# A change to a kernel

A Trainium2 kernel in Tile for eight cores. Each change is traced through the code before it is run; then its result is given, and at the end why.

## The reference

~~~python
import numpy as np
import jax
import jax.numpy as jnp
def _softmax(x, axis=-1):
    return jax.nn.softmax(x, axis=axis)
def _gelu(x):
    return jax.nn.gelu(x, approximate=True)
def _silu(x):
    return jax.nn.silu(x)
def _sigmoid(x):
    return jax.nn.sigmoid(x)
def _layernorm(x, axis=-1, eps=1e-05):
    m = jnp.mean(x, axis=axis, keepdims=True)
    v = jnp.var(x, axis=axis, keepdims=True)
    return (x - m) / jnp.sqrt(v + eps)
def _scatter_add(tgt, idx, src, axis=0):
    return tgt.at[idx].add(src)
def _segment_sum(src, seg, n):
    return jax.ops.segment_sum(src, seg, n)
kernel_name = 'mk_seq_preln_d1_jaxref_r4_a3904e'
def setup_float32(seed: int=0):
    np.random.seed(seed)
    _w = jnp.asarray
    def _L0_attn_setup():
        import jax, jax.numpy as jnp
        from jax import lax
        import numpy as np
        B, S, D = (4, 512, 256)
        D_INNER, D_STATE, D_CONV = (512, 16, 4)
        def silu(v):
            return v * jax.nn.sigmoid(v)
        key = jax.random.key(0)
        ks = jax.random.split(key, 7)
        return {'x': jax.random.normal(ks[0], (B, S, D), jnp.float32), 'w_in': jax.random.normal(ks[1], (D, 2 * D_INNER), jnp.float32) * 0.02, 'conv_w': jax.random.normal(ks[2], (D_INNER, 1, D_CONV), jnp.float32) * 0.1, 'conv_b': jax.random.normal(ks[3], (D_INNER,), jnp.float32) * 0.01, 'w_B': jax.random.normal(ks[4], (D_INNER, D_STATE), jnp.float32) * 0.02, 'w_C': jax.random.normal(ks[5], (D_STATE, D_INNER), jnp.float32) * 0.02, 'w_out': jax.random.normal(ks[6], (D_INNER, D), jnp.float32) * 0.02}
    _L0_attn_in = _L0_attn_setup()
    def _L0_ffn_setup():
        import jax, jax.numpy as jnp
        import numpy as np
        TOP_K = 2
        key = jax.random.key(0)
        ks = jax.random.split(key, 6)
        B, S, D, E = (8, 1024, 256, 8)
        s = 1.0 / np.sqrt(D)
        return {'x': jax.random.normal(ks[0], (B, S, D), dtype=jnp.float32), 'Wr': jax.random.normal(ks[1], (D, E), dtype=jnp.float32) * s, 'br': jnp.zeros((E,), dtype=jnp.float32), 'W1': jax.random.normal(ks[2], (E, D, D), dtype=jnp.float32) * s, 'b1': jnp.zeros((E, D), dtype=jnp.float32), 'W2': jax.random.normal(ks[3], (E, D, D), dtype=jnp.float32) * s, 'b2': jnp.zeros((E, D), dtype=jnp.float32)}
    _L0_ffn_in = _L0_ffn_setup()
    _d = {'L0_attn_x': _L0_attn_in['x'], 'L0_attn_w_in': _L0_attn_in['w_in'], 'L0_attn_conv_w': _L0_attn_in['conv_w'], 'L0_attn_conv_b': _L0_attn_in['conv_b'], 'L0_attn_w_B': _L0_attn_in['w_B'], 'L0_attn_w_C': _L0_attn_in['w_C'], 'L0_attn_w_out': _L0_attn_in['w_out'], 'L0_ffn_Wr': _L0_ffn_in['Wr'], 'L0_ffn_br': _L0_ffn_in['br'], 'L0_ffn_W1': _L0_ffn_in['W1'], 'L0_ffn_b1': _L0_ffn_in['b1'], 'L0_ffn_W2': _L0_ffn_in['W2'], 'L0_ffn_b2': _L0_ffn_in['b2']}
    _x0 = _d['L0_attn_x']
    _d['L0_attn_x'] = jax.random.normal(jax.random.fold_in(jax.random.key(0), 1), (8, 1024, 256), dtype=_x0.dtype)
    del _x0
    return _d
def reference_float32(L0_attn_x, L0_attn_w_in, L0_attn_conv_w, L0_attn_conv_b, L0_attn_w_B, L0_attn_w_C, L0_attn_w_out, L0_ffn_Wr, L0_ffn_br, L0_ffn_W1, L0_ffn_b1, L0_ffn_W2, L0_ffn_b2):
    def _L0_attn_ref(x, w_in, conv_w, conv_b, w_B, w_C, w_out):
        import jax, jax.numpy as jnp
        from jax import lax
        import numpy as np
        B, S, D = (4, 512, 256)
        D_INNER, D_STATE, D_CONV = (512, 16, 4)
        def silu(v):
            return v * jax.nn.sigmoid(v)
        d_inner = conv_w.shape[0]
        d_conv = conv_w.shape[2]
        xz = x @ w_in
        xp, z = jnp.split(xz, 2, axis=-1)
        xc = lax.conv_general_dilated(xp.transpose(0, 2, 1), conv_w, window_strides=(1,), padding=[(d_conv - 1, 0)], dimension_numbers=('NCH', 'OIH', 'NCH'), feature_group_count=d_inner)
        xc = (xc + conv_b[None, :, None]).transpose(0, 2, 1)
        xc = silu(xc)
        h0 = jnp.zeros((xc.shape[0], w_B.shape[1]), xc.dtype)
        def step(h, xt):
            h = h * 0.9 + 0.1 * (xt @ w_B)
            return (h, h @ w_C)
        _, ys = lax.scan(step, h0, xc.transpose(1, 0, 2))
        y = ys.transpose(1, 0, 2) * silu(z)
        return y @ w_out
    def _L0_ffn_ref(x, Wr, br, W1, b1, W2, b2):
        import jax, jax.numpy as jnp
        import numpy as np
        TOP_K = 2
        k = TOP_K
        scores0 = x[:, 0, :] @ Wr + br
        _, idx = jax.lax.top_k(scores0, k)
        W1g, b1g = (W1[idx], b1[idx])
        W2g, b2g = (W2[idx], b2[idx])
        h = jnp.einsum('bsd,bkde->bkse', x, W1g) + b1g[:, :, None, :]
        h = jax.nn.gelu(h, approximate=False)
        o = jnp.einsum('bkse,bkef->bksf', h, W2g) + b2g[:, :, None, :]
        return jnp.sum(o, axis=1) / k
    x = L0_attn_x
    x = x + _L0_attn_ref(_layernorm(x, axis=-1), L0_attn_w_in, L0_attn_conv_w, L0_attn_conv_b, L0_attn_w_B, L0_attn_w_C, L0_attn_w_out)
    x = x + _L0_ffn_ref(_layernorm(x, axis=-1), L0_ffn_Wr, L0_ffn_br, L0_ffn_W1, L0_ffn_b1, L0_ffn_W2, L0_ffn_b2)
    return x
_drawn_inputs = setup_float32
def setup_float32(seed=0):
    import zlib
    import numpy as np
    out = dict(_drawn_inputs(seed))
    spreads = {'L0_ffn_br': (0.0, 0.1), 'L0_ffn_b1': (0.0, 0.8), 'L0_ffn_b2': (0.0, 2.0)}
    factors = {'L0_attn_w_in': 8.0,
     'L0_attn_conv_w': 8.0,
     'L0_attn_conv_b': 8.0,
     'L0_attn_w_B': 8.0,
     'L0_attn_w_C': 8.0,
     'L0_attn_w_out': 8.0,
     'L0_ffn_Wr': 3.65,
     'L0_ffn_W1': 3.131,
     'L0_ffn_W2': 2.772}
    for name, (base, spread) in spreads.items():
        noise = np.random.default_rng([zlib.crc32(name.encode()), seed]).standard_normal(out[name].shape)
        drawn = base * np.exp(spread * noise) if base else spread * noise
        out[name] = jnp.asarray(drawn.astype(out[name].dtype))
    for name, factor in factors.items():
        out[name] = (out[name] * factor).astype(out[name].dtype)
    return out
def setup_inputs():
    return {k: jnp.asarray(v).astype(jnp.bfloat16) for k, v in setup_float32(0).items()}
def reference(**inputs):
    out = reference_float32(**{k: v.astype(jnp.float32) for k, v in inputs.items()})
    return jax.tree.map(lambda v: v.astype(jnp.bfloat16), out)
~~~

## The kernel

This version passes the check below.

~~~python
import numpy as np
import concourse.bass as bass
from concourse import mybir
from concourse.libnrt import (
    PhysicalAddress,
    get_dma_mask_from_physical,
    logical_to_physical_core_id,
)
F32 = mybir.dt.float32
BF = mybir.dt.bfloat16
U32 = mybir.dt.uint32
ALU = mybir.AluOpType
ACT = mybir.ActivationFunctionType
ENG = mybir.EngineType
S, D, DI, NS, NE = 1024, 256, 512, 16, 8
EPS = 1e-5
def input_shard_spec():
    return {"L0_attn_x": (("core_a", "core_b", "hbm"), None, None)}
def kernel(tc, ins, outs):
    nc = tc.nc
    x, w_in = ins["L0_attn_x"], ins["L0_attn_w_in"]
    conv_w, conv_b = ins["L0_attn_conv_w"], ins["L0_attn_conv_b"]
    w_B, w_C, w_out = ins["L0_attn_w_B"], ins["L0_attn_w_C"], ins["L0_attn_w_out"]
    Wr, br = ins["L0_ffn_Wr"], ins["L0_ffn_br"]
    W1, b1, W2, b2 = (ins["L0_ffn_" + n] for n in ("W1", "b1", "W2", "b2"))
    out = outs[0]
    ident_d = nc.inline_tensor(
        np.concatenate([np.eye(128), np.tile(np.eye(32), (4, 1))], axis=1).astype(np.float32),
        name="ident_tbl",
    )
    with (
        tc.tile_pool(name="const", bufs=1) as cp,
        tc.tile_pool(name="work", bufs=1) as wp,
        tc.tile_pool(name="small", bufs=2) as sp,
        tc.tile_pool(name="ps", bufs=8, space=bass.MemoryType.PSUM) as pp,
    ):
        def psum(dt=F32, n=512):
            return pp.tile([128, n], dt, name="ps", tag="ps")
        xs = [cp.tile([128, 2, D], BF, name=f"x{g}") for g in range(4)]
        xv = x[0].rearrange("(g p j) d -> g p j d", g=4, p=128)
        wi = cp.tile([128, 2, 2 * DI], BF, name="wi")
        wiv = w_in.rearrange("(k p) n -> p k n", p=128)
        nc.sync.dma_start(out=xs[0][:], in_=xv[0])
        nc.scalar.dma_start(out=xs[1][:], in_=xv[1])
        nc.sync.dma_start(out=wi[:, :, 0:DI], in_=wiv[:, :, 0:DI])
        nc.scalar.dma_start(out=wi[:, :, DI:], in_=wiv[:, :, DI:])
        nc.sync.dma_start(out=xs[2][:], in_=xv[2])
        nc.sync.dma_start(out=xs[3][:], in_=xv[3])
        ident_f = cp.tile([128, 160], F32, name="ident_f")
        nc.gpsimd.dma_start(out=ident_f[:], in_=ident_d[:])
        cw = cp.tile([128, 4, 4], BF, name="cw")
        nc.gpsimd.dma_start(out=cw[:], in_=conv_w.rearrange("(m p) o k -> p m (o k)", p=128))
        cb = cp.tile([128, 4], BF, name="cb")
        wB = cp.tile([128, 4, 32], BF, name="wB")
        nc.vector.memset(wB[:], 0.0)
        for m in range(4):
            ps_ = slice(32 * m, 32 * m + 32)
            nc.gpsimd.dma_start(
                out=cb[ps_, :],
                in_=conv_b[128 * m : 128 * m + 128].rearrange("(g i) -> i g", g=4),
                allow_slow_non_contiguous=True,
            )
            nc.gpsimd.dma_start(
                out=wB[ps_, :, 0:NS],
                in_=w_B[128 * m : 128 * m + 128, :].rearrange("(g i) s -> i g s", g=4),
            )
        wC = cp.tile([128, DI], BF, name="wC")
        nc.vector.memset(wC[:], 0.0)
        for q in range(4):
            nc.sync.dma_start(out=wC[32 * q : 32 * q + NS, :], in_=w_C[:, :])
        wo = cp.tile([128, 4, D], BF, name="wo")
        nc.sync.dma_start(out=wo[:], in_=w_out.rearrange("(m p) d -> p m d", p=128))
        wr = cp.tile([128, 2, NE], BF, name="wr")
        nc.sync.dma_start(out=wr[:], in_=Wr.rearrange("(k p) e -> p k e", p=128))
        brs = cp.tile([1, NE], BF, name="brs")
        nc.sync.dma_start(out=brs[:], in_=br[None, :])
        ident = cp.tile([128, 128], BF, name="ident")
        nc.vector.tensor_copy(ident[:], ident_f[:, 0:128])
        m32 = cp.tile([128, 32], BF, name="m32")
        nc.vector.tensor_copy(m32[:], ident_f[:, 128:160])
        cwf = cp.tile([128, 4, 4], F32, name="cwf")
        nc.vector.tensor_copy(cwf[:], cw[:])
        cbf = cp.tile([128, 4], F32, name="cbf")
        nc.vector.tensor_copy(cbf[:], cb[:])
        dg = cp.tile([128, 16, 32], BF, name="dg")
        for i in range(16):
            nc.vector.tensor_scalar(
                out=dg[:, i, :], in0=m32[:], scalar1=cwf[:, i // 4, i % 4 : i % 4 + 1],
                scalar2=None, op0=ALU.mult,
            )
        nhalf = cp.tile([128, 2], F32, name="nhalf")
        nc.vector.memset(nhalf[:], -0.5)
        decay = cp.tile([128, 512], F32, name="decay")
        nc.vector.memset(decay[:], 0.9)
        xnT = wp.tile([128, 2, S], BF, name="xnT")
        x1nT = wp.tile([128, 2, S], BF, name="x1nT")
        xpT = wp.tile([128, 4, S + 3], BF, name="xpT")
        nc.vector.memset(xpT[:, :, 0:3], 0.0)
        h = [wp.tile([128, 512], BF, name=f"h{i}") for i in range(2)]
        x1 = [wp.tile([128, 2, D], BF, name=f"x1_{g}") for g in range(4)]
        x1b = [wp.tile([128, 2, D], BF, name=f"x1b_{g}") for g in range(4)]
        w1s = wp.tile([128, 2, 2, D], BF, name="w1s")
        w2s = wp.tile([128, 2, 2, D], BF, name="w2s")
        b1s = wp.tile([128, 2, 2], BF, name="b1s")
        b2s = wp.tile([128, 2, D], BF, name="b2s")
        b2h = wp.tile([128, D], F32, name="b2h")
        mine = [wp.tile([128, 2, D], BF, name=f"mine{g}") for g in range(4)]
        recv = [wp.tile([128, 8, 2 * D], BF, name=f"recv{g}") for g in range(4)]
        def layernorm_T(src, dst, g):
            st = sp.tile([128, 2, 6], F32, name="st")
            mv = sp.tile([128, 2, 2], F32, name="mv")
            for j in range(2):
                nc.vector.bn_stats(out=st[:, j, :], in_=src[:, j, :])
            for j in range(2):
                nc.vector.bn_aggr(out=mv[:, j, :], in_=st[:, j, :])
            ve = sp.tile([128, 2], F32, name="ve")
            nc.vector.tensor_scalar(out=ve[:], in0=mv[:, :, 1], scalar1=EPS, scalar2=None, op0=ALU.add)
            rs = sp.tile([128, 2], F32, name="rs")
            nc.gpsimd.tensor_tensor(out=rs[:], in0=ve[:], in1=nhalf[:], op=ALU.pow)
            xn = sp.tile([128, 2, D], BF, name="xn")
            for j in range(2):
                nc.vector.tensor_scalar(
                    out=xn[:, j, :], in0=src[:, j, :], scalar1=mv[:, j, 0:1],
                    scalar2=rs[:, j : j + 1], op0=ALU.subtract, op1=ALU.mult,
                )
            pt = psum(BF, 1024)
            ptv = pt[:, 0:512].rearrange("p (k j c) -> p k j c", k=2, j=2)
            for j in range(2):
                for k in range(2):
                    nc.tensor.transpose(ptv[:, k, j, :], xn[:, j, 128 * k : 128 * k + 128], ident[:])
            for k in range(2):
                nc.vector.tensor_copy(
                    dst[:, k, 256 * g : 256 * g + 256].rearrange("p (c j) -> p c j", j=2),
                    ptv[:, k].rearrange("p j c -> p c j"),
                )
        def stage1(hf):
            for g in (2 * hf, 2 * hf + 1):
                layernorm_T(xs[g], xnT, g)
            t0 = 512 * hf
            sz = sp.tile([128, 4, 512], BF, name="sz")
            for m in range(4):
                ps = psum()
                for k in range(2):
                    nc.tensor.matmul(ps[:], wi[:, k, 128 * m : 128 * m + 128],
                                     xnT[:, k, t0 : t0 + 512], start=k == 0, stop=k == 1)
                nc.vector.tensor_copy(xpT[:, m, 3 + t0 : 3 + t0 + 512], ps[:])
            for m in range(4):
                ps = psum()
                for k in range(2):
                    nc.tensor.matmul(ps[:], wi[:, k, DI + 128 * m : DI + 128 * m + 128],
                                     xnT[:, k, t0 : t0 + 512], start=k == 0, stop=k == 1)
                nc.scalar.activation(sz[:, m, :], ps[:], ACT.Silu)
            cps = [psum() for _ in range(4)]
            for kk in range(4):
                for g in range(4):
                    for m in range(4):
                        r = slice(32 * g, 32 * g + 32)
                        nc.tensor.matmul(
                            cps[g][32 * m : 32 * m + 32, :], dg[r, 4 * m + kk, :],
                            xpT[r, m, t0 + kk : t0 + kk + 512], start=kk == 0, stop=kk == 3,
                        )
            xc = sp.tile([128, 4, 512], BF, name="xc")
            for g in range(4):
                nc.scalar.activation(xc[:, g, :], cps[g][:], ACT.Silu, bias=cbf[:, g : g + 1])
            ups = psum()
            for g in range(4):
                nc.tensor.matmul(ups[32 * g : 32 * g + 32, :], wB[:, g, :], xc[:, g, :], start=True, stop=True)
            nc.vector.tensor_tensor_scan(
                out=h[hf][:], data0=decay[:], data1=ups[:],
                initial=0.0 if hf == 0 else h[0][:, 511:512], op0=ALU.mult, op1=ALU.add,
            )
            yT = sp.tile([128, 4, 512], BF, name="yT")
            for m in range(4):
                ps = psum()
                nc.tensor.matmul(ps[:], wC[:, 128 * m : 128 * m + 128], h[hf][:], start=True, stop=True)
                nc.vector.scalar_tensor_tensor(
                    out=yT[:, m, :], in0=ps[:], scalar=0.1, in1=sz[:, m, :], op0=ALU.mult, op1=ALU.mult
                )
            for g in (2 * hf, 2 * hf + 1):
                ps = psum()
                for j in range(2):
                    for m in range(4):
                        yv = yT[:, m, 256 * (g % 2) : 256 * (g % 2) + 256].rearrange("p (c j) -> p j c", j=2)
                        nc.tensor.matmul(ps[:, 256 * j : 256 * j + 256], yv[:, j, :], wo[:, m, :],
                                         start=m == 0, stop=m == 3)
                nc.vector.tensor_tensor(
                    out=x1[g][:].rearrange("p j d -> p (j d)"), in0=ps[:],
                    in1=xs[g][:].rearrange("p j d -> p (j d)"), op=ALU.add,
                )
                layernorm_T(x1[g], x1nT, g)
        def route():
            ps = psum()
            for k in range(2):
                nc.tensor.matmul(ps[0:1, 0:NE], x1nT[:, k, 0:1], wr[:, k, :], start=k == 0, stop=k == 1)
            sc = sp.tile([1, NE], F32, name="sc")
            nc.vector.tensor_tensor(out=sc[:], in0=ps[0:1, 0:NE], in1=brs[:], op=ALU.add)
            mx = sp.tile([1, 8], F32, name="mx")
            ix = sp.tile([1, 8], U32, name="ix")
            nc.vector.max_with_indices(mx[:], ix[:], sc[:])
            for e in range(2):
                r = nc.sync.value_load(ix[0:1, e : e + 1], min_val=0, max_val=NE - 1)
                nc.sync.dma_start(out=w1s[:, e], in_=W1[bass.ds(r, 1)].rearrange("o (k p) n -> p (o k) n", p=128))
                nc.sync.dma_start(out=b1s[:, e], in_=b1[bass.ds(r, 1)].rearrange("o (m p) -> p (o m)", p=128),
                                  allow_slow_non_contiguous=True)
            for e in range(2):
                r = nc.gpsimd.value_load(ix[0:1, e : e + 1], min_val=0, max_val=NE - 1)
                nc.gpsimd.dma_start(out=w2s[:, e], in_=W2[bass.ds(r, 1)].rearrange("o (k p) n -> p (o k) n", p=128))
                nc.gpsimd.dma_start(out=b2s[:, e], in_=b2[bass.ds(r, 1)].to_broadcast([128, D]))
            nc.vector.tensor_tensor(out=b2h[:], in0=b2s[:, 0], in1=b2s[:, 1], op=ALU.add)
            nc.vector.tensor_scalar(out=b2h[:], in0=b2h[:], scalar1=0.5, scalar2=None, op0=ALU.mult)
        def stage2(hf, tcc):
            t0 = 512 * hf
            hT = sp.tile([128, 2, 2, 512], BF, name="hT")
            b1f = sp.tile([128, 2, 2], F32, name="b1f")
            nc.vector.tensor_copy(b1f[:], b1s[:])
            for e in range(2):
                for m in range(2):
                    ps = psum()
                    for k in range(2):
                        nc.tensor.matmul(ps[:], w1s[:, e, k, 128 * m : 128 * m + 128],
                                         x1nT[:, k, t0 : t0 + 512], start=k == 0, stop=k == 1)
                    nc.scalar.activation(hT[:, e, m, :], ps[:], ACT.Gelu, bias=b1f[:, e, m : m + 1])
            for g in (2 * hf, 2 * hf + 1):
                for j in range(2):
                    nc.gpsimd.tensor_tensor(out=x1b[g][:, j, :], in0=x1[g][:, j, :], in1=b2h[:], op=ALU.add)
                ps = psum()
                for j in range(2):
                    for e in range(2):
                        for k in range(2):
                            hv = hT[:, e, k, 256 * (g % 2) : 256 * (g % 2) + 256].rearrange("p (c j) -> p j c", j=2)
                            nc.tensor.matmul(ps[:, 256 * j : 256 * j + 256], hv[:, j, :], w2s[:, e, k, :],
                                             start=(e, k) == (0, 0), stop=(e, k) == (1, 1))
                nc.vector.scalar_tensor_tensor(
                    out=mine[g][:].rearrange("p j d -> p (j d)"), in0=ps[:], scalar=0.5,
                    in1=x1b[g][:].rearrange("p j d -> p (j d)"), op0=ALU.mult, op1=ALU.add,
                )
                send(g, tcc)
        ov = out.rearrange("b (g p j) d -> g p b (j d)", g=4, p=128)
        def send(g, tcc):
            mv_ = mine[g][:].rearrange("p j d -> p (j d)")
            for arm in tc.SwitchCoreId([ENG.Pool, ENG.SP], n=128):
                rank = arm.logical % 8
                root = logical_to_physical_core_id(arm.logical - rank, arm.node_id_4)
                pa = PhysicalAddress.from_phys(root, node_id=arm.pa.node_id)
                if rank:
                    tcc.remote_dma(
                        recv[g][:, rank, :], mv_, remote_sem=tcc.sems[g],
                        pid=pa.pnc, routing_id=pa.rid,
                        dma_engine_mask=get_dma_mask_from_physical(arm.pa.phys, root),
                    )
                else:
                    tcc.wait_entry_barrier(synchronizes=[])
                    total = 0
                    for r in range(1, 8):
                        src = logical_to_physical_core_id(arm.logical + r, arm.node_id_4)
                        total += get_dma_mask_from_physical(src, root).bit_count()
                    tcc.wait_inc(tcc.sems[g], total, acquire=[recv[g][:]])
                    nc.sync.dma_start(out=ov[g][:, 0, :], in_=mv_)
                    nc.sync.dma_start(out=ov[g][:, 1:8, :], in_=recv[g][:, 1:8, :])
        stage1(0)
        route()
        stage1(1)
        with tc.collective(replica_groups=[list(range(8))], shared_outs=[r[:] for r in recv], sems=4) as tcc:
            stage2(0, tcc)
            stage2(1, tcc)
~~~

## The check

Each version is built for the chip and then run in the instruction-level simulator with its race detector on. The run must end, and the outputs must be finite and agree with the reference within bounds. A version can fail by a data race, a semaphore race, a deadlock, NaN or inf, wrong values, a read of memory that it has not written, or a refusal by the build. The simulator fills memory that was never written with NaN and refuses most reads of bytes that still belong to an earlier tile. Tile gives a tile its slot at its first write; tiles of one tag take their slots in the order in which the code first writes them, while other ready work may be reordered; a deadlock over slots is found when the kernel is built.

## Change 1, to the kernel above

~~~diff
--- before.py
+++ after.py
@@ -1,4 +1,3 @@
-import numpy as np
 import concourse.bass as bass
 from concourse import mybir
 from concourse.libnrt import (
@@ -6,14 +5,19 @@
     get_dma_mask_from_physical,
     logical_to_physical_core_id,
 )
+from concourse.masks import make_identity
 F32 = mybir.dt.float32
+I32 = mybir.dt.int32
 BF = mybir.dt.bfloat16
 U32 = mybir.dt.uint32
 ALU = mybir.AluOpType
 ACT = mybir.ActivationFunctionType
+AX = mybir.AxisListType
 ENG = mybir.EngineType
 S, D, DI, NS, NE = 1024, 256, 512, 16, 8
 EPS = 1e-5
+RSQRT_SEED = 0x5F3759DF
+CHUNKS = [(0, 1), (2, 3)]
 def input_shard_spec():
     return {"L0_attn_x": (("core_a", "core_b", "hbm"), None, None)}
 def kernel(tc, ins, outs):
@@ -24,174 +28,234 @@
     Wr, br = ins["L0_ffn_Wr"], ins["L0_ffn_br"]
     W1, b1, W2, b2 = (ins["L0_ffn_" + n] for n in ("W1", "b1", "W2", "b2"))
     out = outs[0]
-    ident_d = nc.inline_tensor(
-        np.concatenate([np.eye(128), np.tile(np.eye(32), (4, 1))], axis=1).astype(np.float32),
-        name="ident_tbl",
-    )
+    chunk_of = {g: c for c, gs in enumerate(CHUNKS) for g in gs}
+    NC = len(CHUNKS)
+    width = [256 * len(gs) for gs in CHUNKS]
     with (
         tc.tile_pool(name="const", bufs=1) as cp,
-        tc.tile_pool(name="work", bufs=1) as wp,
-        tc.tile_pool(name="small", bufs=2) as sp,
+        tc.tile_pool(name="small", bufs=4) as sp,
         tc.tile_pool(name="ps", bufs=8, space=bass.MemoryType.PSUM) as pp,
     ):
         def psum(dt=F32, n=512):
             return pp.tile([128, n], dt, name="ps", tag="ps")
-        xs = [cp.tile([128, 2, D], BF, name=f"x{g}") for g in range(4)]
+        def ctile(shape, dt, name):
+            return cp.tile(shape, dt, name=name)
+        recv = [ctile([128, 8, 2 * D], BF, f"recv{g}") for g in range(4)]
+        xs = [ctile([128, 2, D], BF, f"x{g}") for g in range(4)]
+        wi = [ctile([128, 2, DI], BF, f"wi{i}") for i in range(2)]
+        cw = ctile([128, 4, 4], BF, "cw")
+        cb16 = ctile([16, 32], BF, "cb16")
+        wB = ctile([128, 4, 32], BF, "wB")
+        wC = ctile([128, DI], BF, "wC")
+        wo = ctile([128, 4, D], BF, "wo")
+        wr = ctile([128, 2, NE], BF, "wr")
+        brs = ctile([1, NE], BF, "brs")
+        ident = ctile([128, 128], BF, "ident")
+        m32 = ctile([128, 32], BF, "m32")
+        cbf = ctile([128, 4], F32, "cbf")
+        dg = ctile([128, 16, 32], BF, "dg")
+        nhalf = ctile([128, 2], F32, "nhalf")
+        decay = ctile([128, 512], F32, "decay")
+        warm = ctile([128, 512], BF, "warm")
+        ones = ctile([128, 128], BF, "ones")
+        xnT = [ctile([128, 2, w], BF, f"xnT{c}") for c, w in enumerate(width)]
+        x1nT = [ctile([128, 2, w], BF, f"x1nT{c}") for c, w in enumerate(width)]
+        xpT = [[ctile([128, w + 3], BF, f"xpT{c}_{m}") for m in range(4)] for c, w in enumerate(width)]
+        sz = [[ctile([128, w], BF, f"sz{c}_{m}") for m in range(4)] for c, w in enumerate(width)]
+        xc = [[ctile([128, w], BF, f"xc{c}_{m}") for m in range(4)] for c, w in enumerate(width)]
+        yT = [[ctile([128, 256], BF, f"yT{g}_{m}") for m in range(4)] for g in range(4)]
+        hT = [[ctile([128, w], BF, f"hT{c}_{i}") for i in range(4)] for c, w in enumerate(width)]
+        h = [ctile([128, w], BF, f"h{c}") for c, w in enumerate(width)]
+        x1 = [ctile([128, 2, D], BF, f"x1_{g}") for g in range(4)]
+        mine = [ctile([128, 2, D], BF, f"mine{g}") for g in range(4)]
+        w1s = [ctile([128, 2, D], BF, f"w1s{e}") for e in range(2)]
+        w2s = [ctile([128, 2, D], BF, f"w2s{e}") for e in range(2)]
+        b12 = ctile([128, 2 * D], BF, "b12")
+        b1f = ctile([128, 2, 2], F32, "b1f")
+        st = [ctile([128, 2, 6], F32, f"st{i}") for i in range(8)]
+        mv = [ctile([128, 2, 2], F32, f"mv{i}") for i in range(8)]
+        rs = [ctile([128, 2], F32, f"rs{i}") for i in range(8)]
+        xn = [ctile([128, 2, D], BF, f"xn{i}") for i in range(8)]
+        cps, sbank, ups = {}, {}, {}
         xv = x[0].rearrange("(g p j) d -> g p j d", g=4, p=128)
-        wi = cp.tile([128, 2, 2 * DI], BF, name="wi")
         wiv = w_in.rearrange("(k p) n -> p k n", p=128)
-        nc.sync.dma_start(out=xs[0][:], in_=xv[0])
-        nc.scalar.dma_start(out=xs[1][:], in_=xv[1])
-        nc.sync.dma_start(out=wi[:, :, 0:DI], in_=wiv[:, :, 0:DI])
-        nc.scalar.dma_start(out=wi[:, :, DI:], in_=wiv[:, :, DI:])
-        nc.sync.dma_start(out=xs[2][:], in_=xv[2])
-        nc.sync.dma_start(out=xs[3][:], in_=xv[3])
-        ident_f = cp.tile([128, 160], F32, name="ident_f")
-        nc.gpsimd.dma_start(out=ident_f[:], in_=ident_d[:])
-        cw = cp.tile([128, 4, 4], BF, name="cw")
-        nc.gpsimd.dma_start(out=cw[:], in_=conv_w.rearrange("(m p) o k -> p m (o k)", p=128))
-        cb = cp.tile([128, 4], BF, name="cb")
-        wB = cp.tile([128, 4, 32], BF, name="wB")
-        nc.vector.memset(wB[:], 0.0)
-        for m in range(4):
-            ps_ = slice(32 * m, 32 * m + 32)
-            nc.gpsimd.dma_start(
-                out=cb[ps_, :],
-                in_=conv_b[128 * m : 128 * m + 128].rearrange("(g i) -> i g", g=4),
-                allow_slow_non_contiguous=True,
+        def loads():
+            nc.sync.dma_start(out=xs[0][:], in_=xv[0])
+            nc.scalar.dma_start(out=xs[1][:], in_=xv[1])
+            nc.sync.dma_start(out=wi[0][:], in_=wiv[:, :, 0:DI])
+            nc.scalar.dma_start(out=wi[1][:], in_=wiv[:, :, DI:])
+            nc.sync.dma_start(out=cw[:], in_=conv_w.rearrange("(m p) o k -> p m (o k)", p=128))
+            nc.sync.dma_start(out=xs[2][:], in_=xv[2])
+            nc.sync.dma_start(out=xs[3][:], in_=xv[3])
+            nc.sync.dma_start(out=cb16[:], in_=conv_b.rearrange("(r i) -> r i", i=32))
+            for m in range(4):
+                nc.sync.dma_start(
+                    out=wB[32 * m : 32 * m + 32, :, 0:NS],
+                    in_=w_B[128 * m : 128 * m + 128, :].rearrange("(g i) s -> i g s", g=4),
+                )
+            for q in range(4):
+                nc.sync.dma_start(out=wC[32 * q : 32 * q + NS, :], in_=w_C[:, :])
+            nc.sync.dma_start(out=wo[:], in_=w_out.rearrange("(m p) d -> p m d", p=128))
+            nc.sync.dma_start(out=wr[:], in_=Wr.rearrange("(k p) e -> p k e", p=128))
+            nc.sync.dma_start(out=brs[:], in_=br[None, :])
+        def setup():
+            nc.vector.memset(warm[:], 0.0)
+            nc.vector.memset(wB[:], 0.0)
+            nc.vector.memset(nhalf[:], -0.5)
+            nc.vector.memset(wC[:], 0.0)
+            nc.vector.memset(decay[:], 0.9)
+            nc.vector.memset(ones[:], 1.0)
+            nc.vector.memset(b12[:], 0.0)
+            make_identity(nc, ident[:])
+            for m in range(4):
+                nc.vector.memset(xpT[0][m][:, 0:3], 0.0)
+            with nc.allow_low_precision("0/1 mask"):
+                nc.vector.tensor_reduce(
+                    out=m32[:], in_=ident[:].rearrange("p (q c) -> p c q", q=4), axis=AX.X, op=ALU.add
+                )
+        def warmup(n):
+            ps = psum()
+            for _ in range(n):
+                nc.tensor.matmul(ps[:], warm[:, 0:128], warm[:], start=True, stop=True)
+        def diag():
+            nc.gpsimd.tensor_tensor(
+                out=dg[:], in0=m32[:].unsqueeze(1).to_broadcast([128, 16, 32]),
+                in1=cw[:].rearrange("p m k -> p (m k)").unsqueeze(2).to_broadcast([128, 16, 32]),
+                op=ALU.mult,
             )
-            nc.gpsimd.dma_start(
-                out=wB[ps_, :, 0:NS],
-                in_=w_B[128 * m : 128 * m + 128, :].rearrange("(g i) s -> i g s", g=4),
-            )
-        wC = cp.tile([128, DI], BF, name="wC")
-        nc.vector.memset(wC[:], 0.0)
-        for q in range(4):
-            nc.sync.dma_start(out=wC[32 * q : 32 * q + NS, :], in_=w_C[:, :])
-        wo = cp.tile([128, 4, D], BF, name="wo")
-        nc.sync.dma_start(out=wo[:], in_=w_out.rearrange("(m p) d -> p m d", p=128))
-        wr = cp.tile([128, 2, NE], BF, name="wr")
-        nc.sync.dma_start(out=wr[:], in_=Wr.rearrange("(k p) e -> p k e", p=128))
-        brs = cp.tile([1, NE], BF, name="brs")
-        nc.sync.dma_start(out=brs[:], in_=br[None, :])
-        ident = cp.tile([128, 128], BF, name="ident")
-        nc.vector.tensor_copy(ident[:], ident_f[:, 0:128])
-        m32 = cp.tile([128, 32], BF, name="m32")
-        nc.vector.tensor_copy(m32[:], ident_f[:, 128:160])
-        cwf = cp.tile([128, 4, 4], F32, name="cwf")
-        nc.vector.tensor_copy(cwf[:], cw[:])
-        cbf = cp.tile([128, 4], F32, name="cbf")
-        nc.vector.tensor_copy(cbf[:], cb[:])
-        dg = cp.tile([128, 16, 32], BF, name="dg")
-        for i in range(16):
-            nc.vector.tensor_scalar(
-                out=dg[:, i, :], in0=m32[:], scalar1=cwf[:, i // 4, i % 4 : i % 4 + 1],
-                scalar2=None, op0=ALU.mult,
-            )
-        nhalf = cp.tile([128, 2], F32, name="nhalf")
-        nc.vector.memset(nhalf[:], -0.5)
-        decay = cp.tile([128, 512], F32, name="decay")
-        nc.vector.memset(decay[:], 0.9)
-        xnT = wp.tile([128, 2, S], BF, name="xnT")
-        x1nT = wp.tile([128, 2, S], BF, name="x1nT")
-        xpT = wp.tile([128, 4, S + 3], BF, name="xpT")
-        nc.vector.memset(xpT[:, :, 0:3], 0.0)
-        h = [wp.tile([128, 512], BF, name=f"h{i}") for i in range(2)]
-        x1 = [wp.tile([128, 2, D], BF, name=f"x1_{g}") for g in range(4)]
-        x1b = [wp.tile([128, 2, D], BF, name=f"x1b_{g}") for g in range(4)]
-        w1s = wp.tile([128, 2, 2, D], BF, name="w1s")
-        w2s = wp.tile([128, 2, 2, D], BF, name="w2s")
-        b1s = wp.tile([128, 2, 2], BF, name="b1s")
-        b2s = wp.tile([128, 2, D], BF, name="b2s")
-        b2h = wp.tile([128, D], F32, name="b2h")
-        mine = [wp.tile([128, 2, D], BF, name=f"mine{g}") for g in range(4)]
-        recv = [wp.tile([128, 8, 2 * D], BF, name=f"recv{g}") for g in range(4)]
-        def layernorm_T(src, dst, g):
-            st = sp.tile([128, 2, 6], F32, name="st")
-            mv = sp.tile([128, 2, 2], F32, name="mv")
-            for j in range(2):
-                nc.vector.bn_stats(out=st[:, j, :], in_=src[:, j, :])
-            for j in range(2):
-                nc.vector.bn_aggr(out=mv[:, j, :], in_=st[:, j, :])
+        def conv_bias():
+            ps = psum()
+            for m in range(4):
+                nc.tensor.matmul(ps[32 * m : 32 * m + 32, 0:4], cb16[:, :], ident[0:16, 4 * m : 4 * m + 4],
+                                 start=True, stop=True)
+            nc.vector.tensor_copy(cbf[:], ps[:, 0:4])
+        def ln_stats(src, i):
+            for j in range(2):
+                nc.vector.bn_stats(out=st[i][:, j, :], in_=src[:, j, :])
+            for j in range(2):
+                nc.vector.bn_aggr(out=mv[i][:, j, :], in_=st[i][:, j, :])
+        def rstd_pool(i):
             ve = sp.tile([128, 2], F32, name="ve")
-            nc.vector.tensor_scalar(out=ve[:], in0=mv[:, :, 1], scalar1=EPS, scalar2=None, op0=ALU.add)
-            rs = sp.tile([128, 2], F32, name="rs")
-            nc.gpsimd.tensor_tensor(out=rs[:], in0=ve[:], in1=nhalf[:], op=ALU.pow)
-            xn = sp.tile([128, 2, D], BF, name="xn")
+            nc.vector.tensor_scalar(out=ve[:], in0=mv[i][:, :, 1], scalar1=EPS, scalar2=None, op0=ALU.add)
+            nc.gpsimd.tensor_tensor(out=rs[i][:], in0=ve[:], in1=nhalf[:], op=ALU.pow)
+        def rstd_newton(i):
+            ve = sp.tile([128, 2], F32, name="ve")
+            t = sp.tile([128, 2], F32, name="nt")
+            y = rs[i]
+            nc.vector.tensor_scalar(out=ve[:], in0=mv[i][:, :, 1], scalar1=EPS, scalar2=None, op0=ALU.add)
+            nc.vector.tensor_scalar(out=t[:].bitcast(I32), in0=ve[:].bitcast(I32), scalar1=1, scalar2=None,
+                                    op0=ALU.logical_shift_right)
+            nc.vector.tensor_scalar(out=y[:].bitcast(I32), in0=t[:].bitcast(I32), scalar1=-1,
+                                    scalar2=RSQRT_SEED, op0=ALU.mult, op1=ALU.add)
+            for _ in range(3):
+                nc.vector.scalar_tensor_tensor(out=t[:], in0=y[:], scalar=-0.5, in1=y[:], op0=ALU.mult, op1=ALU.mult)
+                nc.vector.tensor_tensor(out=t[:], in0=t[:], in1=ve[:], op=ALU.mult)
+                nc.vector.scalar_tensor_tensor(out=y[:], in0=t[:], scalar=1.5, in1=y[:], op0=ALU.add, op1=ALU.mult)
+        def ln_apply(src, i):
             for j in range(2):
                 nc.vector.tensor_scalar(
-                    out=xn[:, j, :], in0=src[:, j, :], scalar1=mv[:, j, 0:1],
-                    scalar2=rs[:, j : j + 1], op0=ALU.subtract, op1=ALU.mult,
-                )
-            pt = psum(BF, 1024)
-            ptv = pt[:, 0:512].rearrange("p (k j c) -> p k j c", k=2, j=2)
-            for j in range(2):
-                for k in range(2):
-                    nc.tensor.transpose(ptv[:, k, j, :], xn[:, j, 128 * k : 128 * k + 128], ident[:])
+                    out=xn[i][:, j, :], in0=src[:, j, :], scalar1=mv[i][:, j, 0:1],
+                    scalar2=rs[i][:, j : j + 1], op0=ALU.subtract, op1=ALU.mult,
+                )
+        def ln_apply_pool(src, i):
+            nmr = sp.tile([128, 2], F32, name="nmr")
+            nc.vector.scalar_tensor_tensor(out=nmr[:], in0=mv[i][:, :, 0], scalar=-1.0, in1=rs[i][:],
+                                           op0=ALU.mult, op1=ALU.mult)
+            for j in range(2):
+                nc.gpsimd.tensor_scalar(
+                    out=xn[i][:, j, :], in0=src[:, j, :], scalar1=rs[i][:, j : j + 1],
+                    scalar2=nmr[:, j : j + 1], op0=ALU.mult, op1=ALU.add,
+                )
+        def transposes(dst, g, i, engines):
+            off = 256 * CHUNKS[chunk_of[g]].index(g)
             for k in range(2):
-                nc.vector.tensor_copy(
-                    dst[:, k, 256 * g : 256 * g + 256].rearrange("p (c j) -> p c j", j=2),
-                    ptv[:, k].rearrange("p j c -> p c j"),
-                )
-        def stage1(hf):
-            for g in (2 * hf, 2 * hf + 1):
-                layernorm_T(xs[g], xnT, g)
-            t0 = 512 * hf
-            sz = sp.tile([128, 4, 512], BF, name="sz")
+                pt = psum(BF, 1024)
+                for j in range(2):
+                    nc.tensor.transpose(pt[:, 128 * j : 128 * j + 128], xn[i][:, j, 128 * k : 128 * k + 128], ident[:])
+                d_ = dst[chunk_of[g]][:, k, off : off + 256].rearrange("p (c j) -> p c j", j=2)
+                s_ = pt[:, 0:256].rearrange("p (j c) -> p c j", j=2)
+                if engines[k] == "v":
+                    nc.vector.tensor_copy(d_, s_)
+                else:
+                    nc.scalar.copy(d_, s_)
+        def xp(c, engines):
+            w = width[c]
             for m in range(4):
                 ps = psum()
                 for k in range(2):
-                    nc.tensor.matmul(ps[:], wi[:, k, 128 * m : 128 * m + 128],
-                                     xnT[:, k, t0 : t0 + 512], start=k == 0, stop=k == 1)
-                nc.vector.tensor_copy(xpT[:, m, 3 + t0 : 3 + t0 + 512], ps[:])
+                    nc.tensor.matmul(ps[:, 0:w], wi[0][:, k, 128 * m : 128 * m + 128], xnT[c][:, k, :],
+                                     start=k == 0, stop=k == 1)
+                if c:
+                    nc.gpsimd.tensor_copy(xpT[c][m][:, 0:3], xpT[c - 1][m][:, width[c - 1] : width[c - 1] + 3])
+                if engines[m] == "v":
+                    nc.vector.tensor_copy(xpT[c][m][:, 3 : 3 + w], ps[:, 0:w])
+                else:
+                    nc.scalar.copy(xpT[c][m][:, 3 : 3 + w], ps[:, 0:w])
+        def zz(c):
+            w = width[c]
             for m in range(4):
                 ps = psum()
                 for k in range(2):
-                    nc.tensor.matmul(ps[:], wi[:, k, DI + 128 * m : DI + 128 * m + 128],
-                                     xnT[:, k, t0 : t0 + 512], start=k == 0, stop=k == 1)
-                nc.scalar.activation(sz[:, m, :], ps[:], ACT.Silu)
-            cps = [psum() for _ in range(4)]
+                    nc.tensor.matmul(ps[:, 0:w], wi[1][:, k, 128 * m : 128 * m + 128], xnT[c][:, k, :],
+                                     start=k == 0, stop=k == 1)
+                nc.scalar.activation(sz[c][m][:], ps[:, 0:w], ACT.Silu)
+        def conv(c):
+            w = width[c]
+            cps[c] = [psum() for _ in range(4)]
             for kk in range(4):
                 for g in range(4):
                     for m in range(4):
                         r = slice(32 * g, 32 * g + 32)
                         nc.tensor.matmul(
-                            cps[g][32 * m : 32 * m + 32, :], dg[r, 4 * m + kk, :],
-                            xpT[r, m, t0 + kk : t0 + kk + 512], start=kk == 0, stop=kk == 3,
+                            cps[c][g][32 * m : 32 * m + 32, 0:w], dg[r, 4 * m + kk, :],
+                            xpT[c][m][r, kk : kk + w], start=kk == 0, stop=kk == 3,
                         )
-            xc = sp.tile([128, 4, 512], BF, name="xc")
+        def xc_silu(c):
+            w = width[c]
             for g in range(4):
-                nc.scalar.activation(xc[:, g, :], cps[g][:], ACT.Silu, bias=cbf[:, g : g + 1])
-            ups = psum()
+                nc.scalar.activation(xc[c][g][:], cps[c][g][:, 0:w], ACT.Silu, bias=cbf[:, g : g + 1])
+        def bmm(c):
+            w = width[c]
+            ups[c] = psum()
             for g in range(4):
-                nc.tensor.matmul(ups[32 * g : 32 * g + 32, :], wB[:, g, :], xc[:, g, :], start=True, stop=True)
+                nc.tensor.matmul(ups[c][32 * g : 32 * g + 32, 0:w], wB[:, g, :], xc[c][g][:], start=True, stop=True)
+        def scan(c):
+            w = width[c]
             nc.vector.tensor_tensor_scan(
-                out=h[hf][:], data0=decay[:], data1=ups[:],
-                initial=0.0 if hf == 0 else h[0][:, 511:512], op0=ALU.mult, op1=ALU.add,
+                out=h[c][:], data0=decay[:, 0:w], data1=ups[c][:, 0:w],
+                initial=h[c - 1][:, width[c - 1] - 1 : width[c - 1]] if c else 0.0, op0=ALU.mult, op1=ALU.add,
             )
-            yT = sp.tile([128, 4, 512], BF, name="yT")
-            for m in range(4):
-                ps = psum()
-                nc.tensor.matmul(ps[:], wC[:, 128 * m : 128 * m + 128], h[hf][:], start=True, stop=True)
+        def cmm(c):
+            w = width[c]
+            sbank[c] = [psum() for _ in range(4)]
+            for m in range(4):
+                nc.tensor.matmul(sbank[c][m][:, 0:w], wC[:, 128 * m : 128 * m + 128], h[c][:], start=True, stop=True)
+        def gate(c, g):
+            off = 256 * CHUNKS[c].index(g)
+            for m in range(4):
                 nc.vector.scalar_tensor_tensor(
-                    out=yT[:, m, :], in0=ps[:], scalar=0.1, in1=sz[:, m, :], op0=ALU.mult, op1=ALU.mult
-                )
-            for g in (2 * hf, 2 * hf + 1):
-                ps = psum()
-                for j in range(2):
-                    for m in range(4):
-                        yv = yT[:, m, 256 * (g % 2) : 256 * (g % 2) + 256].rearrange("p (c j) -> p j c", j=2)
-                        nc.tensor.matmul(ps[:, 256 * j : 256 * j + 256], yv[:, j, :], wo[:, m, :],
-                                         start=m == 0, stop=m == 3)
-                nc.vector.tensor_tensor(
-                    out=x1[g][:].rearrange("p j d -> p (j d)"), in0=ps[:],
-                    in1=xs[g][:].rearrange("p j d -> p (j d)"), op=ALU.add,
-                )
-                layernorm_T(x1[g], x1nT, g)
+                    out=yT[g][m][:], in0=sbank[c][m][:, off : off + 256], scalar=0.1,
+                    in1=sz[c][m][:, off : off + 256], op0=ALU.mult, op1=ALU.mult,
+                )
+        def outp(g):
+            ps = psum()
+            for j in range(2):
+                for m in range(4):
+                    yv = yT[g][m][:].rearrange("p (c j) -> p j c", j=2)
+                    nc.tensor.matmul(ps[:, 256 * j : 256 * j + 256], yv[:, j, :], wo[:, m, :],
+                                     start=m == 0, stop=m == 3)
+            nc.vector.tensor_tensor(
+                out=x1[g][:].rearrange("p j d -> p (j d)"), in0=ps[:],
+                in1=xs[g][:].rearrange("p j d -> p (j d)"), op=ALU.add,
+            )
+        def ln2(g):
+            ln_stats(x1[g], 4 + g)
+            rstd_pool(4 + g)
+            ln_apply(x1[g], 4 + g)
         def route():
             ps = psum()
             for k in range(2):
-                nc.tensor.matmul(ps[0:1, 0:NE], x1nT[:, k, 0:1], wr[:, k, :], start=k == 0, stop=k == 1)
+                nc.tensor.matmul(ps[0:1, 0:NE], x1nT[0][:, k, 0:1], wr[:, k, :], start=k == 0, stop=k == 1)
             sc = sp.tile([1, NE], F32, name="sc")
             nc.vector.tensor_tensor(out=sc[:], in0=ps[0:1, 0:NE], in1=brs[:], op=ALU.add)
             mx = sp.tile([1, 8], F32, name="mx")
@@ -199,67 +263,122 @@
             nc.vector.max_with_indices(mx[:], ix[:], sc[:])
             for e in range(2):
                 r = nc.sync.value_load(ix[0:1, e : e + 1], min_val=0, max_val=NE - 1)
-                nc.sync.dma_start(out=w1s[:, e], in_=W1[bass.ds(r, 1)].rearrange("o (k p) n -> p (o k) n", p=128))
-                nc.sync.dma_start(out=b1s[:, e], in_=b1[bass.ds(r, 1)].rearrange("o (m p) -> p (o m)", p=128),
-                                  allow_slow_non_contiguous=True)
+                nc.sync.dma_start(out=w1s[e][:], in_=W1[bass.ds(r, 1)].rearrange("o (k p) n -> p (o k) n", p=128))
+                nc.sync.dma_start(out=b12[e : e + 1, 0:D], in_=b1[bass.ds(r, 1)])
             for e in range(2):
                 r = nc.gpsimd.value_load(ix[0:1, e : e + 1], min_val=0, max_val=NE - 1)
-                nc.gpsimd.dma_start(out=w2s[:, e], in_=W2[bass.ds(r, 1)].rearrange("o (k p) n -> p (o k) n", p=128))
-                nc.gpsimd.dma_start(out=b2s[:, e], in_=b2[bass.ds(r, 1)].to_broadcast([128, D]))
-            nc.vector.tensor_tensor(out=b2h[:], in0=b2s[:, 0], in1=b2s[:, 1], op=ALU.add)
-            nc.vector.tensor_scalar(out=b2h[:], in0=b2h[:], scalar1=0.5, scalar2=None, op0=ALU.mult)
-        def stage2(hf, tcc):
-            t0 = 512 * hf
-            hT = sp.tile([128, 2, 2, 512], BF, name="hT")
-            b1f = sp.tile([128, 2, 2], F32, name="b1f")
-            nc.vector.tensor_copy(b1f[:], b1s[:])
+                nc.gpsimd.dma_start(out=w2s[e][:], in_=W2[bass.ds(r, 1)].rearrange("o (k p) n -> p (o k) n", p=128))
+                nc.gpsimd.dma_start(out=b12[e : e + 1, D:], in_=b2[bass.ds(r, 1)])
+        def b1_bias():
+            ps = psum()
+            for m in range(2):
+                nc.tensor.matmul(ps[:, 2 * m : 2 * m + 2], b12[:, 128 * m : 128 * m + 128], ident[:, 0:2],
+                                 start=True, stop=True)
+            nc.vector.tensor_copy(b1f[:].rearrange("p m e -> p (m e)"), ps[:, 0:4])
+        def ffn1(c):
+            w = width[c]
             for e in range(2):
                 for m in range(2):
                     ps = psum()
                     for k in range(2):
-                        nc.tensor.matmul(ps[:], w1s[:, e, k, 128 * m : 128 * m + 128],
-                                         x1nT[:, k, t0 : t0 + 512], start=k == 0, stop=k == 1)
-                    nc.scalar.activation(hT[:, e, m, :], ps[:], ACT.Gelu, bias=b1f[:, e, m : m + 1])
-            for g in (2 * hf, 2 * hf + 1):
-                for j in range(2):
-                    nc.gpsimd.tensor_tensor(out=x1b[g][:, j, :], in0=x1[g][:, j, :], in1=b2h[:], op=ALU.add)
-                ps = psum()
-                for j in range(2):
-                    for e in range(2):
-                        for k in range(2):
-                            hv = hT[:, e, k, 256 * (g % 2) : 256 * (g % 2) + 256].rearrange("p (c j) -> p j c", j=2)
-                            nc.tensor.matmul(ps[:, 256 * j : 256 * j + 256], hv[:, j, :], w2s[:, e, k, :],
-                                             start=(e, k) == (0, 0), stop=(e, k) == (1, 1))
-                nc.vector.scalar_tensor_tensor(
-                    out=mine[g][:].rearrange("p j d -> p (j d)"), in0=ps[:], scalar=0.5,
-                    in1=x1b[g][:].rearrange("p j d -> p (j d)"), op0=ALU.mult, op1=ALU.add,
-                )
-                send(g, tcc)
+                        nc.tensor.matmul(ps[:, 0:w], w1s[e][:, k, 128 * m : 128 * m + 128], x1nT[c][:, k, :],
+                                         start=k == 0, stop=k == 1)
+                    nc.scalar.activation(hT[c][2 * e + m][:], ps[:, 0:w], ACT.Gelu, bias=b1f[:, m, e : e + 1])
+        def ffn2(g):
+            c = chunk_of[g]
+            off = 256 * CHUNKS[c].index(g)
+            ps = psum()
+            for j in range(2):
+                nc.tensor.matmul(ps[:, 256 * j : 256 * j + 256], ones[:], b12[:, D:], start=True, stop=False)
+                for e in range(2):
+                    for k in range(2):
+                        hv = hT[c][2 * e + k][:, off : off + 256].rearrange("p (c j) -> p j c", j=2)
+                        nc.tensor.matmul(ps[:, 256 * j : 256 * j + 256], hv[:, j, :], w2s[e][:, k, :],
+                                         start=False, stop=(e, k) == (1, 1))
+            nc.vector.scalar_tensor_tensor(
+                out=mine[g][:].rearrange("p j d -> p (j d)"), in0=ps[:], scalar=0.5,
+                in1=x1[g][:].rearrange("p j d -> p (j d)"), op0=ALU.mult, op1=ALU.add,
+            )
         ov = out.rearrange("b (g p j) d -> g p b (j d)", g=4, p=128)
-        def send(g, tcc):
-            mv_ = mine[g][:].rearrange("p j d -> p (j d)")
+        def send(gs, tcc):
             for arm in tc.SwitchCoreId([ENG.Pool, ENG.SP], n=128):
                 rank = arm.logical % 8
                 root = logical_to_physical_core_id(arm.logical - rank, arm.node_id_4)
                 pa = PhysicalAddress.from_phys(root, node_id=arm.pa.node_id)
-                if rank:
-                    tcc.remote_dma(
-                        recv[g][:, rank, :], mv_, remote_sem=tcc.sems[g],
-                        pid=pa.pnc, routing_id=pa.rid,
-                        dma_engine_mask=get_dma_mask_from_physical(arm.pa.phys, root),
-                    )
-                else:
+                if not rank:
                     tcc.wait_entry_barrier(synchronizes=[])
-                    total = 0
-                    for r in range(1, 8):
-                        src = logical_to_physical_core_id(arm.logical + r, arm.node_id_4)
-                        total += get_dma_mask_from_physical(src, root).bit_count()
-                    tcc.wait_inc(tcc.sems[g], total, acquire=[recv[g][:]])
-                    nc.sync.dma_start(out=ov[g][:, 0, :], in_=mv_)
-                    nc.sync.dma_start(out=ov[g][:, 1:8, :], in_=recv[g][:, 1:8, :])
-        stage1(0)
-        route()
-        stage1(1)
+                for g in gs:
+                    mv_ = mine[g][:].rearrange("p j d -> p (j d)")
+                    if rank:
+                        tcc.remote_dma(
+                            recv[g][:, rank, :], mv_, remote_sem=tcc.sems[g],
+                            pid=pa.pnc, routing_id=pa.rid,
+                            dma_engine_mask=get_dma_mask_from_physical(arm.pa.phys, root),
+                        )
+                    else:
+                        total = 0
+                        for r in range(1, 8):
+                            src = logical_to_physical_core_id(arm.logical + r, arm.node_id_4)
+                            total += get_dma_mask_from_physical(src, root).bit_count()
+                        tcc.wait_inc(tcc.sems[g], total, acquire=[recv[g][:]])
+                        nc.sync.dma_start(out=ov[g][:, 0, :], in_=mv_)
+                        nc.sync.dma_start(out=ov[g][:, 1:8, :], in_=recv[g][:, 1:8, :])
         with tc.collective(replica_groups=[list(range(8))], shared_outs=[r[:] for r in recv], sems=4) as tcc:
-            stage2(0, tcc)
-            stage2(1, tcc)
+            with tc.manual_schedule(engines={ENG.PE, ENG.DVE, ENG.Activation, ENG.Pool, ENG.SP}):
+                setup()
+                loads()
+                warmup(10)
+                for g in (0, 1):
+                    ln_stats(xs[g], g)
+                    rstd_pool(g)
+                for g in (0, 1):
+                    ln_apply(xs[g], g)
+                    transposes(xnT, g, g, "va")
+                diag()
+                conv_bias()
+                xp(0, "avav")
+                for g in (2, 3):
+                    ln_stats(xs[g], g)
+                    rstd_pool(g)
+                zz(0)
+                for g in (2, 3):
+                    ln_apply_pool(xs[g], g)
+                conv(0)
+                for g in (2, 3):
+                    transposes(xnT, g, g, "vv")
+                xc_silu(0)
+                xp(1, "vvvv")
+                bmm(0)
+                scan(0)
+                zz(1)
+                cmm(0)
+                gate(0, 0)
+                gate(0, 1)
+                conv(1)
+                outp(0)
+                ln2(0)
+                outp(1)
+                transposes(x1nT, 0, 4, "vv")
+                route()
+                xc_silu(1)
+                bmm(1)
+                scan(1)
+                ln2(1)
+                transposes(x1nT, 1, 5, "vv")
+                cmm(1)
+                gate(1, 2)
+                gate(1, 3)
+                b1_bias()
+                ffn1(0)
+                outp(2)
+                ln2(2)
+                ffn2(0)
+                outp(3)
+                ffn2(1)
+                transposes(x1nT, 2, 6, "va")
+                ln2(3)
+                transposes(x1nT, 3, 7, "va")
+                ffn1(1)
+                ffn2(2)
+                ffn2(3)
+                send((0, 1, 2, 3), tcc)
~~~

### Trace

1. Hunks in diff order.
 - Header: `numpy` goes; `make_identity`, `I32`, `AX`, `RSQRT_SEED` and `CHUNKS` come in.
 - Pools: `work` is dropped, `small` goes to 4 buffers, PSUM stays one tag `ps` with 8 slots.
 - Tiles: those of pool `const` are all made through `ctile`, many split per chunk, group or expert; new `warm`, `ones`, `b12`, `cb16`.
 - Loads and setup: DMA order changes, memsets come first, and `m32`, `dg` and `cbf` are computed another way.
 - Layernorm: split into `ln_stats`, `rstd_pool`, `ln_apply`, `ln_apply_pool`, `transposes`; `rstd_newton` is never called.
 - Stage 1: split into `xp`, `zz`, `conv`, `xc_silu`, `bmm`, `scan`, `cmm`, `gate`, `outp`.
 - FFN: biases go through matmuls from `b12`.
 - `send` takes all groups in one switch. The collective now encloses everything, inside `manual_schedule`.

2. Identity and mask. `tensor_reduce(out=m32[:], in_=ident[:].rearrange("p (q c) -> p c q", q=4)` sums q, so m32[p,c] is 1 where p mod 32 = c. That equals the old tiled eye(32). The bf16 result stands inside `allow_low_precision`. `dg` at index 4m+k holds m32 times cw[p,m,k], the same factor as the old `cwf[:, i // 4, i % 4]`. Its operands are SBUF, which Pool may read. Values agree.

3. Convolution bias. `cb16` row r holds conv_b[32r : 32r+32]. The matmul for m gives row 32m+i, column g = cb16[4m+g, i] = conv_b[128m+32g+i]. The old strided DMA put the same element there. Each of the four matmuls has start=True, but they lie in four quadrants; the Trainium skill's PSUM page puts a first matmul's clear at bank by quadrant. `cbf` receives all 128 rows before `xc_silu(0)`.

4. Chunk halo. Does `xpT[1][m][:, 0:3]` hold tokens 509 to 511? `xpT[0][m]` has 515 columns, and token t lies at 3+t. The copy reads columns 512:515, which are those tokens, and it is traced after `xp(0)` wrote them. `xpT[0]` columns 0:3 are memset. For kk=3, `kk : kk + w` is 3:515, inside the tile.

5. Layernorm paths. For g=0, i=0; for x1 of g=3, i=7, so eight state tiles never clash. `ln_apply_pool` forms x·rs + (−mean·rs), which is algebraically the old value; all operands are SBUF. Each `transposes` tile takes two 128-column blocks of one bank, and one engine reads that bank: with "va", DVE has k=0's bank and ACT k=1's. The destination has (c j) with j=2, as before. Offsets are 0 and 256 within a chunk, inside width 512.

6. PSUM slots, with tiles numbered by first write and, pessimistically, rotated over 8: warmup 1, transposes 2–5, conv_bias 6, xp(0) 7–10, zz(0) 11–14, conv(0) 15–18, transposes 19–22, xp(1) 23–26, ups 27, zz(1) 28–31, sbank 32–35, conv(1) 36–39, outp 40–41, transposes 42–43, route 44.
 - Tile 23 follows tile 15, released by `xc_silu(0)`, whose ACT predecessors are zz(0) and earlier.
 - Tile 32 follows 24, a DVE copy before `scan(0)`; tile 35 follows 27, released by `scan(0)`.
 - Tile 40 follows 32, released after `gate(0, 1)`, earlier on DVE.
 - Tile 44 follows 36, which needs `xc_silu(1)`. That is traced after `route()`, but on ACT, where nothing in `route` stands before it; it needs only conv(1), earlier on PE. The wait ends.

7. Slots, continued: bmm(1) 45, transposes 46–47, cmm(1) 48–51, b1_bias 52, ffn1(0) 53–56, outp(2) 57. Tile 45 follows 37 (`xc_silu(1)`). Tile 48 follows 40, whose add precedes on DVE. Tile 53 follows 45, released by `scan(1)`. Tiles 56 and 57 follow 48 and 49, released by `gate(1, 3)`, earlier on DVE. The last part, ffn2 against outp and ln2, has each consumer in the same order as its producer. No cycle of queues appears.

8. Engine order under the manual schedule. Pool, from its first pow to the pow of ln2(1): two pows, `diag`, two pows, `ln_apply_pool`, halo copies, pow of ln2(0), route loads, pow of ln2(1). Does `value_load` on Pool stall DVE? It waits for `ix`, which DVE writes in `route` before `scan(1)` and `ln2(1)`; DVE's `ln_apply` for g=1 then waits for a pow behind that load. `ix` comes first on every path, so this closes. `ve` has four slots, released by Pool in the same order.

9. Router and FFN bias. `route` reads `x1nT[0][:, k, 0:1]`, written by group 0's transposes just above. `b12` is memset whole, then rows 0 and 1 are overwritten by DMA. `b1_bias` gives out[p,e] = b12[e, 128m+p], stored at b1f[p,m,e]; `bias=b1f[:, m, e : e + 1]` matches. The second start=True clears bits only, while the first pair is already complete. In `ffn2`, ones times `b12[:, D:]` is the sum of both b2 rows, halved by `scalar=0.5`, replacing `b2h`. For j=1 the start clears the bits of j=0, whose group has stopped; its data remains.

10. Could a 128-row read of `b12` or `wC` meet unwritten rows? Both are memset whole before their DMAs in trace order; rows 16–31 of each `wC` quadrant stay zero. `wB` likewise.

11. Sending. Nonzero ranks issue four remote copies, each from its own `mine[g]` to its own row of `recv[g]`, with `sems[g]`. The root waits for the entry barrier once, then per g for its total with `acquire=[recv[g][:]]`, and then reads rows 1 to 7. Totals are the same sums. One barrier wait in place of four still precedes every `wait_inc` in the arm. `recv` has no earlier user, so the earlier collective entry finds nothing to overwrite. No nonzero rank waits on the root's data, so no ring of waits forms. How the builder treats `SwitchCoreId` inside `manual_schedule` is not printed.

12. Forecast: values agree, slots resolve and semaphores remain one per group. The riskiest new access is the route tile taking a conv(1) bank, closed by `xc_silu(1)` standing on ACT independently of `route`. What remains is the unprinted handling of the manual schedule; a pass is expected.

Verdict before the run: it passes the check (chance of passing: 77 in 100).

### Result

The version passed the check.

## Why change 1 passed

A near version gave wrong values:

~~~text
AssertionError: relative error 1.008040e+00 > 2e-2
assert 1.0080400898765507 < 0.02
~~~

From that version to this one:

~~~diff
--- before.py
+++ after.py
@@ -326,6 +326,6 @@
         with tc.collective(replica_groups=[list(range(8))], shared_outs=[r[:] for r in recv], sems=4) as tcc:
             with tc.manual_schedule(engines={ENG.PE, ENG.DVE, ENG.Activation, ENG.Pool, ENG.SP}):
+                setup()
                 loads()
-                setup()
                 warmup(10)
                 for g in (0, 1):
~~~

The change gathers all memsets in `setup()` and all input DMAs but the expert loads of `route()` in `loads()`, so the order of the two calls now decides what `wB` and `wC` hold. `nc.vector.memset(wB[:], 0.0)` and `nc.vector.memset(wC[:], 0.0)` cover whole tiles. The DMAs fill only `wB[32 * m : 32 * m + 32, :, 0:NS]` and `wC[32 * q : 32 * q + NS, :]`. Tile tracks writes after writes, so the later traced write stands. With `setup()` first, the zeros remain only in the padding.

In the near version `loads()` comes first. Nothing races, since the order is enforced, but the memsets erase the loaded weights. `bmm` then multiplies by zero, `scan` gives zero `h`, and `cmm` would give zero from either tile alone. `yT` is zero, so `x1` equals the input and the whole attention branch is lost, which also changes what the router reads. The message, a finite `relative error 1.008040e+00`, fits that; it names no tile, but `wB` and `wC` are the only tiles that both helpers write. The two versions differ only in that call order.

The rule comes from the code: a whole-tile memset must precede the partial load. The first kernel traced each memset directly before its DMAs.

On a chip. No chip run of this version is shown, and a pass in the simulator leaves that open.

The trace in hindsight. The forecast was right. Step 10 decided it: "Both are memset whole before their DMAs in trace order" is, for `wC` and for the `wB` that the step adds, the order the near version reverses; the DMAs into `b12` stand in `route()` and follow its memset in both versions. Step 12 ranks the route tile as riskiest, though the near run broke the order of step 10.

Step 11 is false where "The root waits ... per g for its total": `wait_inc` here executes nothing and holds no engine; in the root's arm the read of `recv[g]` waits for the count, so the copy of `mv_` traced before it is not held by that count. Its conclusion stands.

Step 6's tile numbers 1 to 44 recount correctly. Step 2 rests on what `make_identity` writes, and step 11 leaves the `manual_schedule` handling open; the pass settles both for the simulator.

To carry over. When a change gathers memsets and loads into separate helpers, check that every whole-tile memset is still traced before the partial DMA into the same tile; the reversed order is race-free and silently zeroes the data.
